# Decoder layer with convolution mixer, ReLU-feature cross-attention and top-two expert feed-forward

A Trainium2 kernel in raw Bass, and a series of changes to it. Each change is traced through the code, then its result is given.

The kernel runs four batches of 512 positions through a normalised convolution mixer, then cross-attention over 77 context rows with ReLU features, then a top-two expert feed-forward. Each engine has its own program in one block, and named semaphores such as `wq_full`, `num_done` and `att_done` carry every dependency between engines. PE fills eight PSUM banks that successive phases reuse under names such as `uv_bank`, `ks_bank`, `z_bank` and `num`, while ACT and DVE read them into SBUF. The query weights are folded with `projT_sb` one group of four heads per batch and kept as a high and low pair, `feat_hi` and `feat_lo`, which `split_matmul` multiplies by the pair of `y2T`. Routed rows are gathered in blocks of 128, run through their expert, and sent to `ys`.

## The inputs

The reference program's inputs, by name, type and shape:

~~~text
x: float32 [4, 512, 128]
ctx_1024: float32 [4, 77, 128]
L0_attn_Wu: float32 [256, 128]
L0_attn_bu: float32 [256]
L0_attn_Wv: float32 [256, 128]
L0_attn_bv: float32 [256]
L0_attn_Wo: float32 [128, 256]
L0_attn_bo: float32 [128]
L0_attn_zero: float32 [8, 1]
L0_attn_pos: float32 [8, 255]
L0_xattn_Wq: float32 [128, 16, 64]
L0_xattn_Wk: float32 [128, 16, 64]
L0_xattn_Wv: float32 [128, 16, 64]
L0_xattn_Wo: float32 [16, 64, 128]
L0_xattn_proj: float32 [128, 64]
L0_ffn_router_w: float32 [8, 128]
L0_ffn_w_gate: float32 [8, 256, 128]
L0_ffn_w_up: float32 [8, 256, 128]
L0_ffn_w_down: float32 [8, 128, 256]
~~~

## The kernel

This version passes the check below. Parts that the changes do not touch are left out, as marked.

~~~python
import concourse.bass as bass
from concourse import mybir
from contextlib import ExitStack
F32 = mybir.dt.float32
F32R = mybir.dt.float32r
BF16 = mybir.dt.bfloat16
I32 = mybir.dt.int32
U32 = mybir.dt.uint32
ALU = mybir.AluOpType
ACT = mybir.ActivationFunctionType
AX = mybir.AxisListType
P = 128
NB = 4
POS = 512
TPB = POS // P
TILES = NB * TPB
D1 = 256
MH, MHD = 8, 32
CTX = 77
H, DH, M = 16, 64, 128
HA = P + 2
G = 4
NG = H // G
UNITS = H // 2
LAG = 3
E, HID = 8, 256
TOKENS = NB * POS
TOPK = 2
CAP = TOKENS
ROW = P + 2
PAD_ROW = E * CAP
BLOCKS = 40
RUN = TOPK * TOKENS // P + E - 1
RING = 8
XRING = 16
WRING = 8
AHEAD = 4
EARLY = 2 * RING
LATE = BLOCKS - EARLY
EBITS = 3
LN_EPS = 1e-5
RMS_EPS = 1e-8
RELU_EPS = 1e-3
RATIO = float(M) ** -0.5
NO_DEST = TOPK * TOKENS
def decoder_kernel(nc, x, ctxT, wuv, bu, bv, woaT, bo, coef, wk, wv, wq, wo, projT, router, wgu, wd,
                   out, xs, ys):
    with ExitStack() as ctx:
        def sb(name, shape, dt=F32, stack=ctx):
            return stack.enter_context(nc.sbuf_tensor(name, shape, dt))
        def sem(name):
            return ctx.enter_context(nc.semaphore(name))
        X = sb("X", [P, TILES, P])
# ... lines 54 to 85 left out
            def sa(name, shape, dt=F32):
                return sb(name, shape, dt, first)
# ... lines 88 to 113 left out
        V_EPS, RSTD, STD, RMS, INV, SCALE, ONE_RSTD, NEG_SHIFT, SHIFT = range(9)
# ... lines 115 to 134 left out
        t_skip = sb("t_skip", [1, E])
        t_first = sb("t_first", [1, 1])
        t_ge = sb("t_ge", [1, 2, LATE, E])
        t_sum = sb("t_sum", [1, 2, LATE])
        t_tmp = sb("t_tmp", [1, E])
        wgu_sb = sb("wgu_sb", [P, WRING, 2 * HID])
        xb = sb("xb", [P, XRING, ROW])
        xT = sb("xT", [P, 2, P])
        silu_g = sb("silu_g", [P, 2, HID])
        hid = sb("hid", [P, 2, HID])
        yo = sb("yo", [P, XRING, P])
        with ExitStack() as second:
            def sc(name, shape, dt=F32):
                return sb(name, shape, dt, second)
            relu_z = sc("relu_z", [P, 2, POS])
            q = sc("q", [P, 4, POS])
            rden = sc("rden", [P, 2, TPB])
        y_back = sb("y_back", [P, NB, TOPK, POS])
        bank = [ctx.enter_context(nc.psum_tensor(f"bank{i}", [P, POS], F32)) for i in range(2)]
        num = ctx.enter_context(nc.psum_tensor("num", [P, TPB, POS], F32))
        bank += [num[:, i, :] for i in range(4)]
        bank += [ctx.enter_context(nc.psum_tensor(f"bank{i}", [P, POS], F32)) for i in (6, 7)]
        bank = [b if i in (2, 3, 4, 5) else b[:, :] for i, b in enumerate(bank)]
        uv_bank, kv_bank, ks_bank, o_bank, t_bank = bank[0:2], bank[2:4], bank[4:6], bank[6], bank[7]
        fold_bank = uv_bank + ks_bank
        z_bank = bank[0:2]
        ld_x = [sem(f"ld_x{n}") for n in range(NB)]
        ld_proj, ld_ctx, ld_wuv = map(sem, ("ld_proj", "ld_ctx", "ld_wuv"))
        ld_wk = [sem(f"ld_wk{g}") for g in range(NG)]
        ld_wvo = [sem(f"ld_wvo{i}") for i in range(2)]
        ld_wq = sem("ld_wq")
        warm_set, apart = sem("warm_set"), sem("apart")
        ld_bias, ld_small, ld_biaso, ld_woa, ld_wd = map(sem, ("ld_bias", "ld_small", "ld_biaso", "ld_woa", "ld_wd"))
        ld_wgu = [sem(f"ld_wgu{j}") for j in range(WRING)]
        filled = sem("filled")
        waits_passed = sem("waits_passed")
        consts = sem("consts")
        stats_done = sem("stats_done")
        moments_done = sem("moments_done")
        ln1_step = sem("ln1_step")
        ctx_hi_done, ctx_lo_done = sem("ctx_hi_done"), sem("ctx_lo_done")
        wk_full, wk_hi_done, wk_lo_done = sem("wk_full"), sem("wk_hi_done"), sem("wk_lo_done")
        wvo_full, wvo_hi_done, wvo_lo_done = sem("wvo_full"), sem("wvo_hi_done"), sem("wvo_lo_done")
        wq_full, wq_hi_done, wq_lo_done = sem("wq_full"), sem("wq_hi_done"), sem("wq_lo_done")
        xn_done, shortcut_done, biased = sem("xn_done"), sem("shortcut_done"), sem("biased")
        uv_full, uv_evac = sem("uv_full"), sem("uv_evac")
# ... lines 181 to 186 left out
        z_full, relu_done, q_done = map(sem, ("z_full", "relu_done", "q_done"))
        num_done, rden_done, att_done = sem("num_done"), sem("rden_done"), sem("att_done")
        tb_full = sem("tb_full")
        ln3_stats, ln3_moments, ln3_step, y3_done, y3T_done, y3_twice = map(
# ... lines 191 to 196 left out
        tx_full, xT_done = sem("tx_full"), sem("xT_done")
        gu_full, silu_done, hid_done = sem("gu_full"), sem("silu_done"), sem("hid_done")
        dn_full, yo_done = sem("dn_full"), sem("yo_done")
        y_sent = [sem(f"y_sent{j}") for j in range(XRING)]
        ld_y = [sem(f"ld_y{n}") for n in range(NB)]
        add_step = sem("add_step")
        stored = sem("stored")
        block = ctx.enter_context(nc.Block())
        def t_job(kind, n):
            order = [("xn", 0)]
            for m in range(1, NB):
                order += [("xn", m), ("y2", m - 1)]
            order += [("y2", NB - 1)]
            return order.index((kind, n))
        def split_matmul(ps, a_hi, a_lo, b_hi, b_lo, start=True, stop=True):
            nc.tensor.matmul(ps, a_hi, b_hi, start=start, stop=False)
            nc.tensor.matmul(ps, a_hi, b_lo, start=False, stop=False)
            return nc.tensor.matmul(ps, a_lo, b_hi, start=False, stop=stop)
        def batch(t, n):
            return t[:, n, :] if isinstance(n, int) else t[:, bass.ds(n, 1), :].rearrange("p a c -> p (a c)")
        def tile_of(n, t):
            return X[:, TPB * n + t, :] if isinstance(n, int) else \
                X[:, bass.ds(n * TPB + t, 1), :].rearrange("p a c -> p (a c)")
        xs_blocks = xs.rearrange("(a p) c -> p a c", p=P)
        x_view = x.rearrange("n (t p) d -> n p t d", p=P)
        out_view = out.rearrange("n (t p) d -> n p t d", p=P)
        ys_view = ys.rearrange("(n p a) d -> n p (a d)", n=NB, p=P)
        FILL_ROWS = xs_blocks.shape[1]
        CONSTS = 18 + RING
        WARM = 6
        FIRST = 3
        PE_MIXER, PE_Y2, ACT_Y2, DVE_Y2, POOL_LN2 = 2, 6, 6, 3, 2
        POOL_NORM = 3
        SCATTER = (10, 11, 12, 13)
        DVE_NORM = 0
        DVE_ROUTE = (3, 3, 3, 3, 3, 4, 4, 4)
        DVE_TABLE = 5
        ACT_Y3 = 5
        ACT_SECOND = 8
        PE_Y3, PE_LOGITS, PE_RANKS = 5, 6, 8
        ROUTE_STEPS = 21
        TAKEN_STEP, DIFF_STEP = 11, 13
        NEVER_ZERO = -1e-30
        FILLS = 3 * 16
        ROWS_EARLY, WORDS_EARLY, USED, ROWS_LATE, WORDS_LATE = 11, 14, 19, 32, 35
        LN1_STEPS = 10
        gu_bank, tx_bank, dn_bank = bank[0:2], bank[2:4], bank[4:6]
        def turned_x(s, j):
            return (t_bank, o_bank)[s][:, 0:P] if s < 2 else tx_bank[j % 2][:, 0:P]
        def wait_past(eng, semaphore, value):
            if not isinstance(value, int) or value > 0:
                eng.wait_ge(semaphore, value)
        def over_batches(eng, body, end):
            body(0, None)
            for n in range(1, NB):
                body(n, n - 1)
            end()
        def wait_alone(eng, semaphore, value):
            eng.wait_ge(semaphore, value)
            if not isinstance(value, int):
                eng.sem_inc(waits_passed, 1)
        def pipeline(eng, stages, window=None, beside=None, late=None, moved=()):
            depth = max(lag for lag, _ in stages)
            def tick(i, j):
                for lag, fn in stages:
                    s = i * RING + (j - lag)
                    if 0 <= s < RUN and (fn, s) not in moved:
                        fn(s, (j - lag) % RING, i + (j - lag) // RING, *((j - lag,) if window else ()))
# ... lines 265 to 278 left out
        def _(sp):
# ... lines 280 to 282 left out
            for i in range(2):
                part = slice(G * i, G * (i + 1))
                sp.dma_start(wv_sb[:, part, :], wv[:, part, :]).then_inc(ld_wvo[i], 16)
                sp.dma_start(wo_sb[0:DH, part, 0:P], wo[0:DH, part, :]).then_inc(ld_wvo[i], 16)
                sp.dma_start(wo_sb[DH:P, part, P:2 * P], wo[DH:P, part, :]).then_inc(ld_wvo[i], 16)
            sp.dma_start(wuv_sb[:, :], wuv).then_inc(ld_wuv, 16)
            sp.dma_start(X[:, TPB:2 * TPB, :], x_view[1, :, :, :]).then_inc(ld_x[1], 16)
            for dst, src in ((bias_v[:, :], bv), (bias_u[:, :], bu)):
                sp.dma_start(dst, src).then_inc(ld_bias, 16)
            sp.dma_start(wq_sb[:, :, :], wq).then_inc(ld_wq, 16)
            for n in range(2, NB):
                sp.dma_start(X[:, TPB * n:TPB * (n + 1), :], x_view[n, :, :, :]).then_inc(ld_x[n], 16)
# ... lines 295 to 299 left out
            for a in range(0, FILL_ROWS, 43):
                sp.dma_start(xs_blocks[:, a:a + 43, :],
                             pad_row[:, :].unsqueeze(1).broadcast_to([P, 43, ROW])).then_inc(filled, 16)
            sp.wait_ge(wq_lo_done, NG)
            sp.wait_ge(o_full, NB)
            sp.wait_ge(ks_free, UNITS * NB)
            sp.dma_start(wd_sb[:, :, :], wd).then_inc(ld_wd, 16)
            rows_at = {}
            wgu_rows = wgu.rearrange("e p c -> (e p c)").rearrange("(r c) -> r c", r=E * CAP)
            def read_rows(first, last):
                for s in range(first, last):
                    rows_at[s] = sp.value_load(table[0:1, s:s + 1]).with_bounds(min_val=0, max_val=PAD_ROW)
            def load_rows(s):
                if s >= XRING:
                    sp.wait_ge(y_sent[s % XRING], s // XRING * 16)
                sp.dma_start(xb[:, s % XRING, :], xs[bass.ds(rows_at[s], P), :]).then_inc(ld_xb[s % XRING], 16)
            def load_weights(s):
                if s >= WRING:
                    sp.wait_ge(gu_full, s - WRING + 1)
                at = (rows_at[s] & ((E - 1) * CAP)).with_bounds(min_val=0, max_val=(E - 1) * CAP)
                sp.dma_start(wgu_sb[:, s % WRING, :], wgu_rows[bass.ds(at, CAP), :].rearrange("(p a) c -> p (a c)", p=P)
                             ).then_inc(ld_wgu[s % WRING], 16)
# ... lines 322 to 359 left out
        def _(pool):
            g = nc.gpsimd
            made = []
            def const(ins):
                ins.then_inc(consts, 1)
                made.append(ins)
# ... lines 366 to 390 left out
            g.iota(seq[:, :], [[1, LATE]], base=0, channel_multiplier=0,
                   allow_small_or_imprecise_dtypes=True).then_inc(ln1_step, 1)
            g.iota(base[:, :], [[CAP, E]], base=0, channel_multiplier=0,
                   allow_small_or_imprecise_dtypes=True).then_inc(ln1_step, 1)
            def ln1_chain(tiles, before):
                mean, var = moments[:, tiles, 0], moments[:, tiles, 1]
# ... lines 397 to 412 left out
            def scales(n):
                pool.wait_ge(moments_done, TPB * (n + 1))
                ln1_chain(slice(TPB * n, TPB * (n + 1)), LN1_STEPS * n + 2)
            scales(0)
            def ln_rstd(var_ap, step_sem, count):
                g.tensor_scalar(var_eps[:, :], var_ap, LN_EPS, None, ALU.add).then_inc(step_sem, 1)
                pool.wait_ge(step_sem, count + 1)
                g.tensor_tensor(rstd[:, :], var_eps[:, :], p_mhalf[:, 0:TPB], ALU.pow).then_inc(step_sem, 1)
            def ln2(n):
                pool.wait_ge(ln2_moments, TPB * (n + 1))
                ln_rstd(moments_b[:, :, 1], ln2_step, 2 * n)
# ... lines 424 to 443 left out
            def third_norm(m):
                wait_alone(pool, ln3_moments, m * TPB + TPB)
                g.tensor_scalar(var_eps[:, :], moments_b[:, :, 1], LN_EPS, None, ALU.add).then_inc(ln3_step, 1)
                if not isinstance(m, int) or m > 0:
                    wait_alone(pool, sent, m * 16 * TOPK * TPB)
                pool.wait_ge(ln3_step, m * 2 + 1)
                g.tensor_tensor(rstd[:, :], var_eps[:, :], p_mhalf[:, 0:TPB], ALU.pow).then_inc(ln3_step, 1)
                g.tensor_copy(rows[:, :, :, P].bitcast(I32),
                              batch4(dest, m).rearrange("p a k t -> p (a k) t")).then_inc(dest_done, 1)
            def batch4(t, m):
                return t[:, m:m + 1, :, :] if isinstance(m, int) else t[:, bass.ds(m, 1), :, :]
# ... lines 455 to 473 left out
            def last_routing():
                third_norm(NB - 1)
            over_batches(pool, attention, last_routing)
            def send(s, j, turn):
                wait_alone(pool, yo_done, s + 1)
                g.indirect_dma_start(
                    out=ys, out_offset=bass.IndirectOffsetOnAxis(ap=xb[:, s % XRING, P:P + 1].bitcast(I32), axis=0),
                    in_=yo[:, s % XRING, :], in_offset=None, bounds_check=NO_DEST - 1, oob_is_err=False).then_inc(y_sent[s % XRING], 16)
            pipeline(pool, [(2, send)], beside={5: [lambda t=t: scatter(NB - 1, t) for t in range(TPB)]})
        @block.scalar
        def _(act):
            a = nc.scalar
            act.dma_start(projT_sb[0:DH, 0:M], projT).then_inc(ld_proj, 16)
            act.dma_start(projT_sb[DH:P, M:2 * M], projT).then_inc(ld_proj, 16)
            act.dma_start(X[:, 0:TPB, :], x_view[0, :, :, :]).then_inc(ld_x[0], 16)
            act.dma_start(ctxT_sb[:, :], ctxT).then_inc(ld_ctx, 16)
            a.preload_act_table(ACT.Silu)
            def copy(dst, src, **kw):
                return a.activation(dst, src, ACT.Copy, **kw)
            for g in range(NG):
                act.wait_ge(wk_full, g + 1)
                copy(key_hi[:, POS * g:POS * (g + 1)], fold_bank[g], scale=RATIO).then_inc(wk_hi_done, 1)
            act.wait_ge(ld_ctx, 16)
            copy(ctxT_hi[:, :], ctxT_sb[:, :]).then_inc(ctx_hi_done, 1)
            for g in range(NG):
                act.wait_ge(wvo_full, g + 1)
                copy(wvo_hi[:, POS * g:POS * (g + 1)], fold_bank[g]).then_inc(wvo_hi_done, 1)
            act.wait_ge(consts, CONSTS)
            def y2T_high(n):
                act.wait_ge(t_full, t_job("y2", n) + 1)
                copy(y2T_hi[:, n, :], t_bank).then_inc(y2T_hi_done, 1)
            def wq_high(g):
                act.wait_ge(wq_full, g + 1)
                copy(feat_hi[:, POS * g:POS * (g + 1)], uv_bank[0], scale=RATIO).then_inc(wq_hi_done, 1)
            for n in range(NB):
                def values(i):
                    f = NG * n + i
                    act.wait_ge(vw_full, f + 1)
                    if f >= 2:
                        act.wait_ge(ks_full, 2 * (f - 1))
                    copy(vw[:, i % 2, :, 0:P], kv_bank[1][0:CTX, :].rearrange("p (h d) -> p h d", h=G)).then_inc(vw_done, 1)
                def keep_kvw(u):
                    act.wait_ge(ks_full, UNITS * n + u + 1)
                    copy(kvw_sb[:, n, 2 * HA * u:2 * HA * (u + 1)], ks_bank[u % 2][:, 0:2 * HA]).then_inc(ks_free, 1)
                values(0)
                act.wait_ge(t_full, t_job("xn", n) + 1)
                if n:
                    act.wait_ge(uv_full, 4 * n)
                copy(xnT[:, :], t_bank).then_inc(t_free, 1)
                values(1)
                if n == 0:
                    act.wait_ge(ld_bias, 16 * 2)
                for i in range(4):
                    act.wait_ge(uv_full, 4 * n + i + 1)
                    if n and i == 2:
                        act.wait_ge(o_prod, n)
                    dst, bias = (v_hist[:, n, i, :], bias_v) if i < 2 else (u_sb[:, i - 2, :], bias_u)
                    a.activation(dst, uv_bank[i % 2], ACT.Silu, bias=bias[:, i % 2:i % 2 + 1]).then_inc(uv_evac, 1)
                keep_kvw(0)
                keep_kvw(1)
# ... lines 534 to 544 left out
            act.wait_ge(ks_free, UNITS * NB)
            act.wait_ge(wq_lo_done, NG)
            def turned_rows(m):
                act.wait_ge(tb_full, m + 1)
                copy(y3T[:, :], t_bank).then_inc(y3T_done, 1)
            def second_rows(m):
                act.wait_ge(y3_done, m * TPB + TPB)
                copy(rows[:, 1, :, 0:P], rows[:, 0, :, 0:P]).then_inc(y3_twice, 1)
            def second_silu(m):
                act.wait_ge(route, m * ROUTE_STEPS + DIFF_STEP + 1)
                a.activation(l_silu[:, :], l_diff[:, :], ACT.Silu).then_inc(silu_w_done, 1)
            def attention(n, m):
                for k in range(H):
# ... lines 558 to 560 left out
                    a.activation(relu_z[:, k % 2, :], z_bank[k % 2], ACT.Relu).then_inc(relu_done, 1)
                    wait_past(act, num_done, (f - 3) * TPB)
                    act.wait_ge(relu_done, f + 1)
                    if f == 0:
                        act.wait_ge(o_prod, NB)
                    copy(q[:, k % 4, :], relu_z[:, k % 2, :], bias=RELU_EPS).then_inc(q_done, 1)
                    if m is None and k == ACT_Y2:
                        y2T_high(NB - 1)
# ... lines 569 to 574 left out
            def keep_x(s, j, turn):
                act.wait_ge(tx_full, s + 1)
                copy(xT[:, j % 2, :], turned_x(s, j)).then_inc(xT_done, 1)
            def gate(s, j, turn):
                act.wait_ge(gu_full, s + 1)
                a.activation(silu_g[:, j % 2, :], gu_bank[j % 2][:, 0:HID], ACT.Silu).then_inc(silu_done, 1)
            def weigh(s, j, turn):
                act.wait_ge(dn_full, s + 1)
                a.activation(yo[:, s % XRING, :], dn_bank[j % 2][:, 0:P], ACT.Copy,
                             scale=xb[:, s % XRING, P + 1:P + 2]).then_inc(yo_done, 1)
            pipeline(act, [(0, keep_x), (1, gate), (2, weigh)], beside={
                3: [lambda: turned_rows(NB - 1)],
# ... lines 587 to 589 left out
        def _(dve):
            v = nc.vector
            def lo(dst, src, hi, scale=1.0, op=ALU.mult):
                return v.scalar_tensor_tensor(dst, src, scale, hi, op, ALU.subtract)
            def first_moments(n):
                dve.wait_ge(ld_x[n], 16)
                for t in range(TPB * n, TPB * (n + 1)):
                    v.bn_stats(stats[:, t, :], X[:, t, :]).then_inc(stats_done, 1)
                dve.wait_ge(stats_done, TPB * (n + 1))
                for t in range(TPB * n, TPB * (n + 1)):
                    v.bn_aggr(moments[:, t, :], stats[:, t, :]).then_inc(moments_done, 1)
            def wk_low(g):
                dve.wait_ge(wk_hi_done, g + 1)
                part = slice(POS * g, POS * (g + 1))
                lo(key_lo[:, part], fold_bank[g], key_hi[:, part], RATIO).then_inc(wk_lo_done, 1)
            def wvo_low(g):
                dve.wait_ge(wvo_hi_done, g + 1)
                part = slice(POS * g, POS * (g + 1))
                lo(wvo_lo[:, part], fold_bank[g], wvo_hi[:, part]).then_inc(wvo_lo_done, 1)
            v.memset(warm[:, :], 1.0).then_inc(warm_set, 1)
            v.memset(projT_sb[0:DH, M:2 * M], 0.0).then_inc(apart, 1)
            v.memset(projT_sb[DH:P, 0:M], 0.0).then_inc(apart, 1)
            v.memset(wo_sb[0:DH, :, P:2 * P], 0.0).then_inc(apart, 1)
            v.memset(wo_sb[DH:P, :, 0:P], 0.0).then_inc(apart, 1)
            first_moments(0)
            for g in range(NG):
                wk_low(g)
            dve.wait_ge(ctx_hi_done, 1)
            lo(ctxT_lo[:, :], ctxT_sb[:, :], ctxT_hi[:, :]).then_inc(ctx_lo_done, 1)
            wvo_low(0)
            wvo_low(1)
            def first_norm(n):
                dve.wait_ge(ln1_step, LN1_STEPS * (n + 1) + 2)
                if n:
                    dve.wait_ge(t_full, t_job("xn", n - 1) + 1)
                for t in range(TPB * n, TPB * (n + 1)):
                    v.tensor_scalar(xn[:, t % TPB, :], X[:, t, :], moments[:, t, 0:1], ln1[:, SCALE, t:t + 1],
                                    ALU.subtract, ALU.mult).then_inc(xn_done, 1)
            first_norm(0)
            steps = [0]
            def conv(ins):
                steps[0] += 1
                ins.then_inc(conv_step, 1)
            def residual(n):
                dve.wait_ge(o_full, n + 1)
                dve.wait_ge(biased, n + 1)
                part = X[:, TPB * n:TPB * (n + 1), :].rearrange("p t c -> p (t c)")
                v.tensor_tensor(part, part, o_bank, ALU.add).then_inc(o_free, 1)
                dve.wait_ge(o_free, n + 1)
                for t in range(TPB):
                    v.bn_stats(stats[:, t, :], X[:, TPB * n + t, :]).then_inc(ln2_stats, 1)
                dve.wait_ge(ln2_stats, TPB * (n + 1))
                for t in range(TPB):
                    v.bn_aggr(moments_b[:, t, :], stats[:, t, :]).then_inc(ln2_moments, 1)
            def second_norm(n):
                dve.wait_ge(ln2_step, 2 * (n + 1))
                for t in range(TPB):
                    v.tensor_scalar(y2[:, t, :], X[:, TPB * n + t, :], moments_b[:, t, 0:1], rstd[:, t:t + 1],
                                    ALU.subtract, ALU.mult).then_inc(y2_done, 1)
            def y2T_low(n):
                dve.wait_ge(y2T_hi_done, n + 1)
                lo(y2T_lo[:, n, :], t_bank, y2T_hi[:, n, :]).then_inc(t_free, 1)
            def wq_low(g):
                dve.wait_ge(wq_hi_done, g + 1)
                part = slice(POS * g, POS * (g + 1))
                lo(feat_lo[:, part], uv_bank[0], feat_hi[:, part], RATIO).then_inc(wq_lo_done, 1)
            def keys(n, i):
                f = NG * n + i
                dve.wait_ge(kp_full, f + 1)
                if f >= 2:
                    dve.wait_ge(ks_full, 2 * (f - 1))
                v.tensor_scalar(kp[:, i % 2, :], kv_bank[0][0:CTX, :], 0.0, RELU_EPS, ALU.max, ALU.add).then_inc(kp_done, 1)
            keys(0, 0)
            wvo_low(2)
            wvo_low(3)
            for n in range(NB):
                def convolve(m):
                    for j in range(2):
                        if m == n:
                            conv(v.tensor_scalar(acc[:, n % 2, j, :], v_hist[:, 0, j, :], coef_sb[:, j, m:m + 1], None, ALU.mult))
                        else:
                            dve.wait_ge(conv_step, steps[0] - 1)
                            conv(v.scalar_tensor_tensor(acc[:, n % 2, j, :], v_hist[:, n - m, j, :], coef_sb[:, j, m:m + 1],
                                                        acc[:, n % 2, j, :], ALU.mult, ALU.add))
# ... lines 674 to 708 left out
            def over(ap, dim, shape):
                return ap.unsqueeze(dim).broadcast_to(shape)
# ... lines 711 to 714 left out
            def table_steps(first, count, start, stop):
                for make, wait in blocks_table(first, count)[start:stop]:
                    if wait and tcount[0]:
                        dve.wait_ge(table_step, tcount[0])
                    tcount[0] += 1
                    make().then_inc(table_step, 1)
            o = slice(0, 1)
            def blocks_table(first, count):
                steps = []
                def tstep(make, wait=True):
                    steps.append((make, wait))
                early = first == 0
# ... lines 727 to 745 left out
                if early:
                    tstep(lambda: v.tensor_scalar(table[o, 0:count], t_sum[o, 1, 0:count], float(PAD_ROW), None, ALU.min))
                else:
                    tstep(lambda: v.tensor_scalar(table[o, first:first + count], t_sum[o, 1, 0:count], t_first[o, 0:1],
                                                  float(PAD_ROW), ALU.add, ALU.min))
                assert len(steps) == (ROWS_EARLY if early else ROWS_LATE - USED)
                words = slice(first // RING, (first + count) // RING)
                tstep(lambda: v.scalar_tensor_tensor(t_sum[o, 0, 0:count], t_sum[o, 0, 0:count], float(E - 1),
                                                     shifts[o, 0:count // RING, :].rearrange("p a b -> p (a b)"),
                                                     ALU.min, ALU.mult), False)
                tstep(lambda: v.tensor_reduce(t_sum[o, 1, 0:count // RING],
                                              t_sum[o, 0, 0:count].rearrange("p (a b) -> p a b", b=RING), AX.X, ALU.add))
                tstep(lambda: v.tensor_copy(word_of[o, words], t_sum[o, 1, 0:count // RING]))
                assert len(steps) == (WORDS_EARLY if early else WORDS_LATE - USED)
                if early:
                    tstep(lambda: v.tensor_tensor(t_start[o, :], t_end[o, :], t_nb[o, :], ALU.subtract), False)
                    tstep(lambda: v.tensor_scalar(t_tmp[o, :], t_end[o, :], float(EARLY), None, ALU.min), False)
                    tstep(lambda: v.scalar_tensor_tensor(t_used[o, 0:E], t_start[o, :], float(EARLY), t_tmp[o, :], ALU.min, ALU.subtract))
                    tstep(lambda: v.tensor_tensor(t_skip[o, :], t_used[o, 0:E], t_used[o, 1:E + 1], ALU.subtract))
                    tstep(lambda: v.tensor_scalar(t_first[o, :], t_used[o, 0:1], -float(P), None, ALU.mult), False)
                    assert len(steps) == USED
                return steps
            def weighted_sum(n, h):
                f = n * H + h
                dve.wait_ge(num_done, f * TPB + TPB)
                banks = num[:, 2 * (h % 2):2 * (h % 2) + 2, 0:2 * HA].rearrange("p b (t c) -> p b t c", t=2)
                v.reciprocal(rden[:, h % 2, :].rearrange("p (b t) -> p b t", t=2), banks[:, :, :, P]).then_inc(rden_done, 1)
                wait_past(dve, att_done, f * TPB)
                dve.wait_ge(rden_done, f + 1)
                for t in range(TPB):
                    v.scalar_tensor_tensor(tile_of(n, t), banks[:, t // 2, t % 2, 0:P], rden[:, h % 2, t:t + 1], tile_of(n, t),
                                           ALU.mult, ALU.add).then_inc(att_done, 1)
            def third_moments(m):
                wait_alone(dve, att_done, m * H * TPB + H * TPB)
                for t in range(TPB):
                    v.bn_stats(stats[:, t, :], tile_of(m, t)).then_inc(ln3_stats, 1)
                wait_alone(dve, ln3_stats, m * TPB + TPB)
                for t in range(TPB):
                    v.bn_aggr(moments_b[:, t, :], stats[:, t, :]).then_inc(ln3_moments, 1)
            def third_norm(m):
                dve.wait_ge(ln3_step, m * 2 + 2)
                for t in range(TPB):
                    v.tensor_scalar(rows[:, 0, t, 0:P], tile_of(m, t), moments_b[:, t, 0:1], rstd[:, t:t + 1],
                                    ALU.subtract, ALU.mult).then_inc(y3_done, 1)
            def routing(m):
                count = [0]
                def step(make, wait=True):
                    if wait:
                        wait_alone(dve, route, m * ROUTE_STEPS + count[0] + 1)
                    count[0] += 1
                    make().then_inc(route, 1)
                kk, ke, e3 = [P, TPB, TOPK], [P, TPB, TOPK, E], [P, TPB, E]
                def top():
                    dve.wait_ge(logits_full, m + 1)
                    for t in range(TPB):
                        step(lambda: v.max(top_v[:, t, :], logits[:, t, :]), False)
                def top_index():
                    for t in range(TPB):
                        step(lambda: v.max_index(top_i[:, t, :], top_v[:, t, :], logits[:, t, :]), t == 0)
                def choose():
                    step(lambda: v.tensor_copy(top_f[:, :, :], top_i[:, :, 0:TOPK]))
                    step(lambda: v.tensor_tensor(chosen[:, :, :, :], over(top_f[:, :, :], 3, ke),
                                                 iota_e[:, :].unsqueeze(1).unsqueeze(1).broadcast_to(ke), ALU.is_equal))
                def take():
                    step(lambda: v.tensor_tensor(taken[:, :, :], chosen[:, :, 0, :], chosen[:, :, 1, :], ALU.add))
                def difference():
                    step(lambda: v.tensor_tensor(l_diff[:, :], top_v[:, :, 1], top_v[:, :, 0], ALU.subtract), False)
                    step(lambda: v.tensor_scalar(l_diff[:, :], l_diff[:, :], NEVER_ZERO, None, ALU.min))
                def slots():
                    dve.wait_ge(rank_full, m + 1)
                    step(lambda: v.tensor_tensor(slot_e[:, :, :], rank, over(base[:, :], 1, e3), ALU.add), False)
                    step(lambda: v.tensor_tensor(slot_k[:, :, :, :], chosen[:, :, :, :], over(slot_e[:, :, :], 2, ke), ALU.mult))
                def places():
                    step(lambda: v.tensor_reduce(slot_f[:, :, :], slot_k[:, :, :, :], AX.X, ALU.add))
                    step(lambda: v.tensor_tensor(base[:, :], base[:, :], total, ALU.add), False)
                    step(lambda: v.tensor_copy(slot_i[:, :, :], slot_f[:, :, :]))
                def weights():
                    weight = rows[:, :, :, P + 1]
                    step(lambda: v.reciprocal(l_inv[:, :], l_diff[:, :]), False)
                    dve.wait_ge(silu_w_done, m + 1)
                    step(lambda: v.tensor_tensor(weight[:, 1, :], l_silu[:, :], l_inv[:, :], ALU.mult))
                    step(lambda: v.tensor_scalar(weight[:, 0, :], weight[:, 1, :], -1.0, 1.0, ALU.mult, ALU.add))
                    assert count[0] == ROUTE_STEPS, count[0]
# ... lines 829 to 850 left out
            def last_routing():
                third_moments(NB - 1)
            over_batches(dve, attention, last_routing)
            def hidden(s, j, turn):
                dve.wait_ge(silu_done, s + 1)
                v.tensor_tensor(hid[:, j % 2, :], gu_bank[j % 2][:, HID:2 * HID], silu_g[:, j % 2, :], ALU.mult).then_inc(hid_done, 1)
# ... lines 857 to 874 left out
        def _(pe):
            def transposes(dst, srcs):
                for i, src in enumerate(srcs):
                    last = nc.tensor.transpose(dst[:, P * i:P * (i + 1)], src, ident[:, :])
                return last
            pe.wait_ge(warm_set, 1)
            for i in range(WARM):
                nc.tensor.matmul(t_bank, warm[:, 0:P], warm[:, :], start=True, stop=True)
            def project(ps, w, g):
                for i in range(G // 2):
                    last = nc.tensor.matmul(ps[:, 2 * M * i:2 * M * (i + 1)], w[:, G // 2 * g + i, :], projT_sb[:, :],
                                            start=True, stop=True)
                return last
            pe.wait_ge(ld_proj, 32)
            pe.wait_ge(apart, 2)
            for g in range(NG):
                pe.wait_ge(ld_wk[g], 16)
                project(fold_bank[g], wk_sb, g).then_inc(wk_full, 1)
            pe.wait_ge(apart, 4)
            for g in range(NG):
                pe.wait_ge(ld_wvo[g // 2], 48)
                pe.wait_ge(wk_lo_done, g + 1)
                for i in range(G // 2):
                    last = nc.tensor.matmul(fold_bank[g][:, 2 * P * i:2 * P * (i + 1)], wv_sb[:, G // 2 * g + i, :],
                                            wo_sb[:, G // 2 * g + i, :], start=True, stop=True)
                last.then_inc(wvo_full, 1)
            def turn(kind, n):
                if t_job(kind, n):
                    pe.wait_ge(t_free, t_job(kind, n))
            def mixer_out(n):
# ... lines 905 to 909 left out
                for t in range(TPB):
                    part = slice(P * t, P * (t + 1))
                    for j in range(2):
                        last = nc.tensor.matmul(o_bank[:, part], acc[:, n % 2, j, part], woa_sb[:, j, :],
                                                start=j == 0, stop=j == 1)
                last.then_inc(o_full, 1)
            def y2_back(n):
                pe.wait_ge(y2_done, TPB * (n + 1))
                turn("y2", n)
                transposes(t_bank, [y2[:, t, :] for t in range(TPB)]).then_inc(t_full, 1)
            for n in range(NB):
# ... lines 921 to 934 left out
                def kvw(u):
                    job = UNITS * n + u
                    if job >= 2:
                        pe.wait_ge(ks_free, job - 1)
                    pe.wait_ge(kp_done, NG * n + u // 2 + 1)
                    pe.wait_ge(vw_done, NG * n + u // 2 + 1)
                    for i in range(2):
                        h = 2 * (u % 2) + i
                        last = nc.tensor.matmul(ks_bank[u % 2][:, HA * i:HA * (i + 1)], kp[:, (u // 2) % 2, M * h:M * (h + 1)],
                                                vw[:, (u // 2) % 2, h, :], start=True, stop=True)
                    last.then_inc(ks_full, 1)
                if n == 0:
                    pe.wait_ge(ctx_lo_done, 1)
# ... lines 948 to 957 left out
                for i in range(4):
                    if 4 * n + i >= 2:
                        pe.wait_ge(uv_evac, 4 * n + i - 1)
                    if n and i == 0:
                        pe.wait_ge(wq_lo_done, n)
                    w = slice(P * ((i + 2) % 4), P * ((i + 2) % 4 + 1))
                    nc.tensor.matmul(uv_bank[i % 2], wuv_sb[:, w], xnT[:, :], start=True, stop=True).then_inc(uv_full, 1)
                    if n and i == 0:
                        mixer_out(n - 1)
                if n == 0:
                    pe.wait_ge(wvo_lo_done, NG)
                kvw(0)
                kvw(1)
                context(2)
                kvw(2)
                kvw(3)
                context(3)
                kvw(4)
                kvw(5)
                pe.wait_ge(uv_evac, 4 * n + 4)
                if n == 0:
                    pe.wait_ge(ld_wq, 16)
                project(uv_bank[0], wq_sb, n).then_inc(wq_full, 1)
                kvw(6)
                kvw(7)
                if n:
                    y2_back(n - 1)
            pe.wait_ge(wq_lo_done, NG)
            pe.wait_ge(ks_free, UNITS * NB)
            def features(n, h):
                wait_past(pe, relu_done, n * H + h - 1)
                part = slice(M * h, M * (h + 1))
                split_matmul(z_bank[h % 2], feat_hi[:, part], feat_lo[:, part], batch(y2T_hi, n), batch(y2T_lo, n)
                             ).then_inc(z_full, 1)
            def numerators(n, h):
                f = n * H + h
                pe.wait_ge(q_done, f + 1)
                kvw_h = batch(kvw_sb[:, :, HA * h:HA * (h + 1)], n)
                for t in range(TPB):
                    part = slice(P * t, P * (t + 1))
                    if t % 2 == 0:
                        wait_past(pe, att_done, (f - 2) * TPB + t + 2)
                    nc.tensor.matmul(num[:, 2 * (h % 2) + t // 2, HA * (t % 2):HA * (t % 2 + 1)], q[:, h % 4, part], kvw_h,
                                     start=True, stop=True).then_inc(num_done, 1)
            def turn_rows(m):
                pe.wait_ge(y3_done, m * TPB + TPB)
                transposes(t_bank, [rows[:, 0, t, 0:P] for t in range(TPB)]).then_inc(tb_full, 1)
            def router_logits(m):
                pe.wait_ge(y3T_done, m + 1)
                pe.wait_ge(route, m * ROUTE_STEPS + 1)
                for t in range(TPB):
                    last = nc.tensor.matmul(o_bank[:, E * t:E * (t + 1)], y3T[:, P * t:P * (t + 1)], router_sb[:, :],
                                            start=t == 0, stop=t == TPB - 1, skip_group_check=True)
                last.then_inc(logits_full, 1)
            def ranks(m):
                pe.wait_ge(route, m * ROUTE_STEPS + TAKEN_STEP + 1)
                nc.tensor.matmul(o_bank[:, 64:64 + TPB * E], before[:, :], taken[:, :, :].rearrange("p t e -> p (t e)"),
                                 start=True, stop=False, skip_group_check=True)
                for t in range(TPB):
                    if t + 1 < TPB:
# ... lines 1018 to 1020 left out
                    last = nc.tensor.matmul(o_bank[:, 128:128 + E], ones_bf[:, :], taken[:, t, :],
                                            start=False, stop=t == TPB - 1, skip_group_check=True)
                last.then_inc(rank_full, 1)
            def attention(n, m):
                for k in range(H):
# ... lines 1026 to 1045 left out
            def load_experts(i):
                words[:] = [pe.value_load(word_of[0:1, bass.ds(w, 1)]) if not isinstance(w, int) or 0 <= w < BLOCKS // RING
                            else None for w in (i - 1, i)]
            def last_routing():
                for h in range(H - LAG, H):
                    if h == H - 1:
                        pe.wait_ge(table_step, WORDS_EARLY)
                        load_experts(0)
                    numerators(NB - 1, h)
            over_batches(pe, attention, last_routing)
            pe.wait_ge(ld_wd, 16)
            def turn_x(s, j, turn, offset):
                pe.wait_ge(ld_xb[s % XRING], s // XRING * 16 + 16)
                wait_past(pe, xT_done, s - 1)
                if s == 2:
                    pe.wait_ge(att_done, (NB * H - 1) * TPB)
                nc.tensor.transpose(turned_x(s, j), xb[:, s % XRING, 0:P], ident[:, :]).then_inc(tx_full, 1)
            def gate_up(s, j, turn, offset):
                pe.wait_ge(ld_wgu[s % WRING], s // WRING * 16 + 16)
                pe.wait_ge(xT_done, s + 1)
                wait_past(pe, hid_done, s - 1)
                for c in range(2 * HID // P):
                    part = slice(P * c, P * (c + 1))
                    last = nc.tensor.matmul(gu_bank[j % 2][:, part], wgu_sb[:, s % WRING, part], xT[:, j % 2, :],
                                            start=True, stop=True)
                last.then_inc(gu_full, 1)
            def down(s, j, turn, offset):
                e = expert(offset)
                pe.wait_ge(hid_done, s + 1)
                wait_past(pe, yo_done, s - 1)
                for c in range(2):
                    part = slice(P * c, P * (c + 1))
                    last = nc.tensor.matmul(dn_bank[j % 2][:, 0:P], hid[:, j % 2, part], one_expert(wd_sb[:, bass.ds(e, 1), part]),
                                            start=c == 0, stop=c == 1)
                last.then_inc(dn_full, 1)
            def expert(offset):
                word = words[0] if offset < 0 else words[1]
                return ((word >> (EBITS * (offset % RING))) & (E - 1)).with_bounds(min_val=0, max_val=E - 1)
            def one_expert(ap):
                return ap.rearrange("p a c -> p (a c)")
            def next_experts(i):
                if i:
                    load_experts(i)
# ... lines 1089 to 1093 left out
def kernel(**inputs):
# ... lines 1095 to 1099 left out
    arrays = {
# ... lines 1101 to 1106 left out
        "bo": np.tile(w["attn_bo"].reshape(1, P), (P, 1)),
# ... lines 1108 to 1119 left out
    for name, a in arrays.items():
        feed["in_" + name] = np.ascontiguousarray(a)
        args.append(nc.dram_tensor("in_" + name, a.shape, F32, kind="ExternalInput").ap())
    out = nc.dram_tensor("out", (NB, POS, P), F32, kind="ExternalOutput").ap()
    dispatched = nc.dram_tensor("dispatched", (PAD_ROW + P, ROW), F32, kind="Internal").ap()
    expert_out = nc.dram_tensor("expert_out", (TOPK * TOKENS, P), F32, kind="Internal").ap()
# ... lines 1126 to 1129 left out
~~~

## The check

Each version is built for the chip and then run in the instruction-level simulator with its race detector on. The run must end, and the outputs must be finite and agree with the reference within bounds. A version can fail by a data race (a PSUM bank conflict among them), a semaphore race, a deadlock, NaN or inf, wrong values, a read of memory that it has not written, or a refusal by the build. The simulator fills memory that was never written with NaN and refuses most reads of bytes that still belong to an earlier tile.

## Change 1, to the kernel above

~~~diff
--- before.py
+++ after.py
@@ -150,7 +150,8 @@
             q = sc("q", [P, 4, POS])
             rden = sc("rden", [P, 2, TPB])
         y_back = sb("y_back", [P, NB, TOPK, POS])
-        bank = [ctx.enter_context(nc.psum_tensor(f"bank{i}", [P, POS], F32)) for i in range(2)]
+        front = ctx.enter_context(nc.psum_tensor("front", [P, 2, POS], F32))
+        bank = [front[:, i, :] for i in range(2)]
         num = ctx.enter_context(nc.psum_tensor("num", [P, TPB, POS], F32))
         bank += [num[:, i, :] for i in range(4)]
         bank += [ctx.enter_context(nc.psum_tensor(f"bank{i}", [P, POS], F32)) for i in (6, 7)]
@@ -212,6 +213,12 @@
             nc.tensor.matmul(ps, a_hi, b_hi, start=start, stop=False)
             nc.tensor.matmul(ps, a_hi, b_lo, start=False, stop=False)
             return nc.tensor.matmul(ps, a_lo, b_hi, start=False, stop=stop)
+        halves = front[:, :, 0:2 * M]
+        def by_parity(t, g):
+            return t[:, POS * g:POS * (g + 1)].rearrange("p (o c) -> p o c", o=2)
+        def feature_part(h):
+            at = G * (h // G) + 2 * (h % 2) + h % G // 2
+            return slice(M * at, M * (at + 1))
         def batch(t, n):
             return t[:, n, :] if isinstance(n, int) else t[:, bass.ds(n, 1), :].rearrange("p a c -> p (a c)")
         def tile_of(n, t):
@@ -504,7 +511,7 @@
                 copy(y2T_hi[:, n, :], t_bank).then_inc(y2T_hi_done, 1)
             def wq_high(g):
                 act.wait_ge(wq_full, g + 1)
-                copy(feat_hi[:, POS * g:POS * (g + 1)], uv_bank[0], scale=RATIO).then_inc(wq_hi_done, 1)
+                copy(by_parity(feat_hi, g), halves, scale=RATIO).then_inc(wq_hi_done, 1)
             for n in range(NB):
                 def values(i):
                     f = NG * n + i
@@ -986,7 +993,7 @@
             pe.wait_ge(ks_free, UNITS * NB)
             def features(n, h):
                 wait_past(pe, relu_done, n * H + h - 1)
-                part = slice(M * h, M * (h + 1))
+                part = feature_part(h)
                 split_matmul(z_bank[h % 2], feat_hi[:, part], feat_lo[:, part], batch(y2T_hi, n), batch(y2T_lo, n)
                              ).then_inc(z_full, 1)
             def numerators(n, h):
~~~

The two separate PSUM banks become slices of one tensor `front`, `wq_high` copies `halves` into `feat_hi` through `by_parity`, and `features` takes its columns from `feature_part`. Two things are to be checked: whether both banks under `halves` hold the current group's `wq` product when `wq_high` reads them, and whether `feat_hi` and `feat_lo` both hold head `h` at `feature_part(h)`.

`project(uv_bank[0], wq_sb, n).then_inc(wq_full, 1)` is unchanged. Its two matmuls write 256 columns each, so `uv_bank[0]` holds heads 4g to 4g+3 in four blocks of 128. `uv_bank[1]` was last written by the `wuv_sb` matmul with `i` = 3, so the second half of `halves` holds no `wq` product.

`wq_low` still computes `lo(feat_lo[:, part], uv_bank[0], feat_hi[:, part], RATIO)`: bank 0 times `RATIO`, minus whatever `feat_hi` holds. The foreign values therefore cancel, up to rounding, in the sum of the pair that `split_matmul` uses. Blocks 0, 1, 2, 3 of that sum are heads 4g, 4g+1, 4g+2, 4g+3.

`feature_part(h)` takes blocks 0, 2, 1, 3 for `h % G` = 0, 1, 2, 3. Head 4g+1 is computed from head 4g+2's columns, and the reverse. `numerators` then multiplies by `kvw_sb[:, :, HA * h:HA * (h + 1)]`, which `keep_kvw` stored in natural order. Eight of the sixteen heads attend with another head's features, and `weighted_sum` adds the result into `X`.

Verdict: it gives wrong values.

Result: the version gave wrong values.

~~~text
output 0 (4, 512, 128): relative error 3.240e-02 (under 2e-2 is asked for); farthest at (2, 384, 69): -1.9013049602508545 for -0.09079045057296753
~~~

## Change 2, to the kernel above

~~~diff
--- before.py
+++ after.py
@@ -150,11 +150,12 @@
             q = sc("q", [P, 4, POS])
             rden = sc("rden", [P, 2, TPB])
         y_back = sb("y_back", [P, NB, TOPK, POS])
-        bank = [ctx.enter_context(nc.psum_tensor(f"bank{i}", [P, POS], F32)) for i in range(2)]
+        front = ctx.enter_context(nc.psum_tensor("front", [P, 2, POS], F32))
+        bank = [front[:, i, :] for i in range(2)]
         num = ctx.enter_context(nc.psum_tensor("num", [P, TPB, POS], F32))
         bank += [num[:, i, :] for i in range(4)]
         bank += [ctx.enter_context(nc.psum_tensor(f"bank{i}", [P, POS], F32)) for i in (6, 7)]
-        bank = [b if i in (2, 3, 4, 5) else b[:, :] for i, b in enumerate(bank)]
+        bank = [b if i < 6 else b[:, :] for i, b in enumerate(bank)]
         uv_bank, kv_bank, ks_bank, o_bank, t_bank = bank[0:2], bank[2:4], bank[4:6], bank[6], bank[7]
         fold_bank = uv_bank + ks_bank
         z_bank = bank[0:2]
@@ -212,6 +213,12 @@
             nc.tensor.matmul(ps, a_hi, b_hi, start=start, stop=False)
             nc.tensor.matmul(ps, a_hi, b_lo, start=False, stop=False)
             return nc.tensor.matmul(ps, a_lo, b_hi, start=False, stop=stop)
+        halves = front[:, :, 0:2 * M]
+        def by_parity(t, g):
+            return t[:, POS * g:POS * (g + 1)].rearrange("p (o c) -> p o c", o=2)
+        def feature_part(h):
+            at = G * (h // G) + 2 * (h % 2) + h % G // 2
+            return slice(M * at, M * (at + 1))
         def batch(t, n):
             return t[:, n, :] if isinstance(n, int) else t[:, bass.ds(n, 1), :].rearrange("p a c -> p (a c)")
         def tile_of(n, t):
@@ -651,8 +658,7 @@
                 lo(y2T_lo[:, n, :], t_bank, y2T_hi[:, n, :]).then_inc(t_free, 1)
             def wq_low(g):
                 dve.wait_ge(wq_hi_done, g + 1)
-                part = slice(POS * g, POS * (g + 1))
-                lo(feat_lo[:, part], uv_bank[0], feat_hi[:, part], RATIO).then_inc(wq_lo_done, 1)
+                lo(by_parity(feat_lo, g), halves, by_parity(feat_hi, g), RATIO).then_inc(wq_lo_done, 1)
             def keys(n, i):
                 f = NG * n + i
                 dve.wait_ge(kp_full, f + 1)
@@ -977,7 +983,12 @@
                 pe.wait_ge(uv_evac, 4 * n + 4)
                 if n == 0:
                     pe.wait_ge(ld_wq, 16)
-                project(uv_bank[0], wq_sb, n).then_inc(wq_full, 1)
+                for i in range(G // 2):
+                    for odd in range(2):
+                        rows_h = slice(DH * odd, DH * (odd + 1))
+                        last = nc.tensor.matmul(uv_bank[odd][:, M * i:M * (i + 1)], wq_sb[rows_h, G // 2 * n + i, :],
+                                                projT_sb[rows_h, M * odd:M * (odd + 1)], start=True, stop=True)
+                last.then_inc(wq_full, 1)
                 kvw(6)
                 kvw(7)
                 if n:
@@ -986,7 +997,7 @@
             pe.wait_ge(ks_free, UNITS * NB)
             def features(n, h):
                 wait_past(pe, relu_done, n * H + h - 1)
-                part = slice(M * h, M * (h + 1))
+                part = feature_part(h)
                 split_matmul(z_bank[h % 2], feat_hi[:, part], feat_lo[:, part], batch(y2T_hi, n), batch(y2T_lo, n)
                              ).then_inc(z_full, 1)
             def numerators(n, h):
~~~

The `wq` product is computed per head into both `uv_bank` entries, now slices of `front`, while `wq_low` and `features` use a parity-ordered layout. Two things are to be checked: whether `uv_bank[1]` is free from the new matmuls until `wq_low` has read it, and whether the columns `wq_high` copies into `feat_hi` are those `wq_low` subtracts from `halves`.

Ahead of the new matmuls stands `pe.wait_ge(uv_evac, 4 * n + 4)`, so ACT has read all four `uv` products of the batch. The next batch writes `uv_bank[1]` at `i` = 1, behind the `wq_lo_done` wait at `i` = 0. `features` stands behind `pe.wait_ge(wq_lo_done, NG)`. The bank is free until `wq_low` has read it.

Head 4n + 2i + odd lands at column `M * i` of `uv_bank[odd]`. Columns 256 to 511 of bank 0 keep the `uv` product of `i` = 2: the Trainium skill, "PSUM — Partial Sum Buffer", says `first_mm` clears bits and leaves unwritten bytes readable. `wq_high` copies them into blocks 2 and 3 of `feat_hi`, where the odd heads belong.

`wq_low` subtracts that same stored `feat_hi` from `RATIO` times `halves`, so each pair sums to its head, at the block `feature_part` names: 2o + i. `split_matmul` multiplies both parts by `y2T_hi`. Beyond the rounding of `feat_lo`, the foreign values survive only against `y2T_lo`, a rounding remainder, so the odd heads lose low-order accuracy and keep their values.

Verdict: it passes the check.

Result: the version passed the check.

## Change 3, on top of change 2

~~~diff
--- before.py
+++ after.py
@@ -155,7 +155,7 @@
         num = ctx.enter_context(nc.psum_tensor("num", [P, TPB, POS], F32))
         bank += [num[:, i, :] for i in range(4)]
         bank += [ctx.enter_context(nc.psum_tensor(f"bank{i}", [P, POS], F32)) for i in (6, 7)]
-        bank = [b if i < 6 else b[:, :] for i, b in enumerate(bank)]
+        bank = [b if i in (2, 3, 4, 5) else b[:, :] for i, b in enumerate(bank)]
         uv_bank, kv_bank, ks_bank, o_bank, t_bank = bank[0:2], bank[2:4], bank[4:6], bank[6], bank[7]
         fold_bank = uv_bank + ks_bank
         z_bank = bank[0:2]
@@ -511,7 +511,7 @@
                 copy(y2T_hi[:, n, :], t_bank).then_inc(y2T_hi_done, 1)
             def wq_high(g):
                 act.wait_ge(wq_full, g + 1)
-                copy(feat_hi[:, POS * g:POS * (g + 1)], uv_bank[0], scale=RATIO).then_inc(wq_hi_done, 1)
+                copy(by_parity(feat_hi, g), halves, scale=RATIO).then_inc(wq_hi_done, 1)
             for n in range(NB):
                 def values(i):
                     f = NG * n + i
~~~

`wq_high` now copies `halves` into `feat_hi` through `by_parity`, and the first two entries of `bank` are sliced again with `[:, :]`. Two things are to be checked: whether `feat_hi`, `feat_lo` and `feature_part` place every head at the same columns, and whether both banks of `halves` stay unwritten from `wq_full` until `wq_lo_done`.

The four matmuls write head 4g + 2i + odd to columns `M * i` of `uv_bank[odd]`, which fills the 256 columns per bank that `halves` spans. `by_parity` views 512 stored columns as two runs of 256, so block 2·odd + i receives that head. `wq_high` stores through this view, and `wq_low` reads `halves` and `by_parity(feat_hi, g)` and stores `by_parity(feat_lo, g)` the same way. For `h % G` = 0, 1, 2, 3, `feature_part` gives blocks 0, 2, 1, 3, which is 2·odd + i each time. All three agree. The `[:, :]` on the first two entries selects the whole of each slice.

ACT reads after `wq_full`, and DVE reads after `wq_hi_done`. On PE, `kvw(6)` and `kvw(7)` write `ks_bank`, and `y2_back` writes `t_bank`. The next batch reaches the banks at `uv` matmul `i` = 0, behind `pe.wait_ge(wq_lo_done, n)`, whose n counts the groups already finished; `i` = 1 follows it. After the fourth group, `features` stands behind `pe.wait_ge(wq_lo_done, NG)`. Both banks keep the group's product until DVE has finished with it.

Verdict: it passes the check.

Result: the version passed the check.

## Change 4, on top of change 3

~~~diff
--- before.py
+++ after.py
@@ -155,7 +155,7 @@
         num = ctx.enter_context(nc.psum_tensor("num", [P, TPB, POS], F32))
         bank += [num[:, i, :] for i in range(4)]
         bank += [ctx.enter_context(nc.psum_tensor(f"bank{i}", [P, POS], F32)) for i in (6, 7)]
-        bank = [b if i in (2, 3, 4, 5) else b[:, :] for i, b in enumerate(bank)]
+        bank = [b if i < 6 else b[:, :] for i, b in enumerate(bank)]
         uv_bank, kv_bank, ks_bank, o_bank, t_bank = bank[0:2], bank[2:4], bank[4:6], bank[6], bank[7]
         fold_bank = uv_bank + ks_bank
         z_bank = bank[0:2]
@@ -997,7 +997,7 @@
             pe.wait_ge(ks_free, UNITS * NB)
             def features(n, h):
                 wait_past(pe, relu_done, n * H + h - 1)
-                part = feature_part(h)
+                part = slice(M * h, M * (h + 1))
                 split_matmul(z_bank[h % 2], feat_hi[:, part], feat_lo[:, part], batch(y2T_hi, n), batch(y2T_lo, n)
                              ).then_inc(z_full, 1)
             def numerators(n, h):
~~~

`features` takes head `h` from columns `M * h` to `M * (h + 1)` instead of from `feature_part(h)`, and the first two `bank` entries are used unsliced. Two things are to be checked: whether `front[:, i, :]` serves every user of `bank` as a `[P, POS]` view, and whether those columns of `feat_hi` and `feat_lo` hold head `h`.

`front[:, i, :]` fixes the middle index of a `[P, 2, POS]` tensor, which leaves a two-dimensional `[P, POS]` view. Entries 2 to 5 of `bank` are the same kind of slice of `num` and were already used without `[:, :]`. Users such as `uv_bank[i % 2]`, `z_bank[h % 2]` and `gu_bank[j % 2][:, part]` use two dimensions, so this place holds.

In the version it starts from, the matmuls put head 4n + 2i + odd at columns `M * i` of `uv_bank[odd]`. `by_parity` stores bank 0 in blocks 0 and 1 of a group and bank 1 in blocks 2 and 3. Both `feat_hi` and `feat_lo` therefore hold heads 4g, 4g+2, 4g+1, 4g+3 in that order.

`slice(M * h, M * (h + 1))` takes block 1 for head 4g+1, which holds head 4g+2, and block 2 for head 4g+2, which holds head 4g+1. `numerators` then pairs `q[:, h % 4, part]` with `kvw_sb[:, :, HA * h:HA * (h + 1)]`, kept in natural order by `keep_kvw`. Two heads in each group of four, eight of sixteen, use each other's query features, and `weighted_sum` adds wrong attention into `X`.

Verdict: it gives wrong values.

Result: the version gave wrong values.

~~~text
output 0 (4, 512, 128): relative error 3.240e-02 (under 2e-2 is asked for); farthest at (2, 384, 69): -1.9013166427612305 for -0.09079045057296753
~~~

## Change 5, on top of change 2

~~~diff
--- before.py
+++ after.py
@@ -511,7 +511,7 @@
                 copy(y2T_hi[:, n, :], t_bank).then_inc(y2T_hi_done, 1)
             def wq_high(g):
                 act.wait_ge(wq_full, g + 1)
-                copy(feat_hi[:, POS * g:POS * (g + 1)], uv_bank[0], scale=RATIO).then_inc(wq_hi_done, 1)
+                copy(by_parity(feat_hi, g), halves, scale=RATIO).then_inc(wq_hi_done, 1)
             for n in range(NB):
                 def values(i):
                     f = NG * n + i
~~~

`wq_high` now copies both banks of `halves` into `feat_hi` through `by_parity`, in place of the whole of `uv_bank[0]`. Two things are to be checked: whether the matmuls before `wq_full` write every column that `halves` reads, and whether `feat_hi` has the same head order as `feat_lo` and `feature_part`.

Each batch issues four matmuls, `i` = 0, 1 and `odd` = 0, 1, each writing 128 columns at `M * i` of `uv_bank[odd]`. Together they cover columns 0 to 255 of both banks, the 512 columns that `halves` reads. Only `last` increments `wq_full`; the Trainium skill, "TensorE: Matmul & The Clock Gate", says matmuls complete in program order, so one increment covers all four. Rows 0 to 63 feed only bank 0 and rows 64 to 127 only bank 1, so no bank is written from two row tiles. `uv_evac` at 4n + 4 has freed both banks beforehand, and `wq_lo_done` holds back the next `uv` matmul.

`by_parity(feat_hi, g)` puts bank `odd`, column block i, into block 2·odd + i, which is head 4g + 2i + odd. `wq_low` takes `halves` and `feat_hi` through the same view into `by_parity(feat_lo, g)`. `feature_part` maps `h % G` = 0, 1, 2, 3 to blocks 0, 2, 1, 3, equal to 2·odd + i. `feat_hi` is the scaled head, `feat_lo` is its remainder, and `features` reads both at the same columns.

Verdict: it passes the check.

Result: the version passed the check.
